# Attention stage of the macaron kernel: start-up memsets, Exp warm-up, and the row-shift hand-off from VectorE to the DMA queue

A Trainium2 kernel in raw Bass, reviewed for correctness before it was run.

## The reference

~~~python
import numpy as np
import jax
import jax.numpy as jnp
def _softmax(x, axis=-1):
    return jax.nn.softmax(x, axis=axis)
def _gelu(x):
    return jax.nn.gelu(x, approximate=True)
def _silu(x):
    return jax.nn.silu(x)
def _sigmoid(x):
    return jax.nn.sigmoid(x)
def _layernorm(x, axis=-1, eps=1e-05):
    m = jnp.mean(x, axis=axis, keepdims=True)
    v = jnp.var(x, axis=axis, keepdims=True)
    return (x - m) / jnp.sqrt(v + eps)
def _scatter_add(tgt, idx, src, axis=0):
    return tgt.at[idx].add(src)
def _segment_sum(src, seg, n):
    return jax.ops.segment_sum(src, seg, n)
kernel_name = 'mk_macaron_d1_jaxref_r4_947964'
def setup_inputs(seed: int=0):
    np.random.seed(seed)
    _w = jnp.asarray
    def _L0_attn_setup():
        import jax, jax.numpy as jnp
        import numpy as np
        B, S, E, H = (2, 512, 256, 16)
        HD = E // H
        def _rope_tables(seq_len, head_dim, dtype=jnp.float32):
            i = jnp.arange(head_dim // 2, dtype=dtype)
            angles = jnp.power(jnp.asarray(10000.0, dtype), 2.0 * i / head_dim)
            theta = jnp.arange(seq_len, dtype=dtype)[:, None] * angles[None, :]
            cos = jnp.cos(theta)[None, :, None, :]
            sin = jnp.sin(theta)[None, :, None, :]
            return (cos, sin)
        def _apply_rope(t, cos, sin):
            tr, ti = (t[..., 0::2], t[..., 1::2])
            out_r = tr * cos - ti * sin
            out_i = tr * sin + ti * cos
            return jnp.stack([out_r, out_i], axis=-1).reshape(t.shape)
        key = jax.random.key(seed)
        ks = jax.random.split(key, 5)
        x = jax.random.normal(ks[0], (B, S, E), dtype=jnp.float32)
        w_q = jax.random.normal(ks[1], (H * HD, E), dtype=jnp.float32) * 0.02
        w_k = jax.random.normal(ks[2], (H * HD, E), dtype=jnp.float32) * 0.02
        w_v = jax.random.normal(ks[3], (H * HD, E), dtype=jnp.float32) * 0.02
        w_o = jax.random.normal(ks[4], (E, H * HD), dtype=jnp.float32) * 0.02
        return {'x': x, 'w_q': w_q, 'w_k': w_k, 'w_v': w_v, 'w_o': w_o}
    _L0_attn_in = _L0_attn_setup()
    def _L0_ffn_setup():
        import jax, jax.numpy as jnp
        import numpy as np
        BLOCK = 16
        _GRID = jnp.array([0.0, 0.5, 1.0, 1.5, 2.0, 3.0, 4.0, 6.0], dtype=jnp.float32)
        _MID = jnp.array([0.25, 0.75, 1.25, 1.75, 2.5, 3.5, 5.0], dtype=jnp.float32)
        def fp4_quant_dequant(x):
            shape = x.shape
            xb = x.reshape(shape[:-1] + (shape[-1] // BLOCK, BLOCK))
            scale = jnp.max(jnp.abs(xb), axis=-1, keepdims=True) / 6.0
            scale = jnp.maximum(scale, jnp.float32(1e-12))
            xn = xb / scale
            idx = jnp.searchsorted(_MID, jnp.abs(xn))
            q = _GRID[idx] * jnp.sign(xn) * scale
            return q.reshape(shape)
        def fp4_linear(x, w):
            xq = fp4_quant_dequant(x)
            wq = fp4_quant_dequant(w)
            return jnp.einsum('bsk,nk->bsn', xq, wq)
        key = jax.random.key(seed)
        k1, k2, k3, k4 = jax.random.split(key, 4)
        H, I = (256, 704)
        x = jax.random.normal(k1, (4, 1024, H), dtype=jnp.float32)
        w_gate = jax.random.normal(k2, (I, H), dtype=jnp.float32) * 0.02
        w_up = jax.random.normal(k3, (I, H), dtype=jnp.float32) * 0.02
        w_down = jax.random.normal(k4, (H, I), dtype=jnp.float32) * 0.02
        return {'x': x, 'w_gate': w_gate, 'w_up': w_up, 'w_down': w_down}
    _L0_ffn_in = _L0_ffn_setup()
    _d = {'L0_attn_x': _L0_attn_in['x'], 'L0_attn_w_q': _L0_attn_in['w_q'], 'L0_attn_w_k': _L0_attn_in['w_k'], 'L0_attn_w_v': _L0_attn_in['w_v'], 'L0_attn_w_o': _L0_attn_in['w_o'], 'L0_ffn_w_gate': _L0_ffn_in['w_gate'], 'L0_ffn_w_up': _L0_ffn_in['w_up'], 'L0_ffn_w_down': _L0_ffn_in['w_down']}
    _x0 = _d['L0_attn_x']
    _d['L0_attn_x'] = jax.random.normal(jax.random.fold_in(jax.random.key(seed), 1), (1, 4096, 256), dtype=_x0.dtype)
    del _x0
    return _d
def reference(L0_attn_x, L0_attn_w_q, L0_attn_w_k, L0_attn_w_v, L0_attn_w_o, L0_ffn_w_gate, L0_ffn_w_up, L0_ffn_w_down):
    def _L0_attn_ref(x, w_q, w_k, w_v, w_o):
        import jax, jax.numpy as jnp
        import numpy as np
        B, S, E, H = (2, 512, 256, 16)
        HD = E // H
        def _rope_tables(seq_len, head_dim, dtype=jnp.float32):
            i = jnp.arange(head_dim // 2, dtype=dtype)
            angles = jnp.power(jnp.asarray(10000.0, dtype), 2.0 * i / head_dim)
            theta = jnp.arange(seq_len, dtype=dtype)[:, None] * angles[None, :]
            cos = jnp.cos(theta)[None, :, None, :]
            sin = jnp.sin(theta)[None, :, None, :]
            return (cos, sin)
        def _apply_rope(t, cos, sin):
            tr, ti = (t[..., 0::2], t[..., 1::2])
            out_r = tr * cos - ti * sin
            out_i = tr * sin + ti * cos
            return jnp.stack([out_r, out_i], axis=-1).reshape(t.shape)
        b, s, _ = x.shape
        q = (x @ w_q.T).reshape(b, s, H, HD)
        k = (x @ w_k.T).reshape(b, s, H, HD)
        v = (x @ w_v.T).reshape(b, s, H, HD)
        cos, sin = _rope_tables(s, HD, x.dtype)
        q = _apply_rope(q, cos, sin)
        k = _apply_rope(k, cos, sin)
        att = jnp.einsum('bqhd,bkhd->bhqk', q, k) / jnp.sqrt(jnp.asarray(HD, x.dtype))
        att = jax.nn.softmax(att, axis=-1)
        y = jnp.einsum('bhqk,bkhd->bqhd', att, v).reshape(b, s, H * HD)
        return y @ w_o.T
    def _L0_ffn_ref(x, w_gate, w_up, w_down):
        import jax, jax.numpy as jnp
        import numpy as np
        BLOCK = 16
        _GRID = jnp.array([0.0, 0.5, 1.0, 1.5, 2.0, 3.0, 4.0, 6.0], dtype=jnp.float32)
        _MID = jnp.array([0.25, 0.75, 1.25, 1.75, 2.5, 3.5, 5.0], dtype=jnp.float32)
        def fp4_quant_dequant(x):
            shape = x.shape
            xb = x.reshape(shape[:-1] + (shape[-1] // BLOCK, BLOCK))
            scale = jnp.max(jnp.abs(xb), axis=-1, keepdims=True) / 6.0
            scale = jnp.maximum(scale, jnp.float32(1e-12))
            xn = xb / scale
            idx = jnp.searchsorted(_MID, jnp.abs(xn))
            q = _GRID[idx] * jnp.sign(xn) * scale
            return q.reshape(shape)
        def fp4_linear(x, w):
            xq = fp4_quant_dequant(x)
            wq = fp4_quant_dequant(w)
            return jnp.einsum('bsk,nk->bsn', xq, wq)
        gate = fp4_linear(x, w_gate)
        y = fp4_linear(x, w_up)
        h = jax.nn.silu(gate) * y
        return fp4_linear(h, w_down)
    x = L0_attn_x
    x = x + 0.5 * _L0_ffn_ref(_layernorm(x, axis=-1), L0_ffn_w_gate, L0_ffn_w_up, L0_ffn_w_down)
    x = x + _L0_attn_ref(_layernorm(x, axis=-1), L0_attn_w_q, L0_attn_w_k, L0_attn_w_v, L0_attn_w_o)
    x = x + 0.5 * _L0_ffn_ref(_layernorm(x, axis=-1), L0_ffn_w_gate, L0_ffn_w_up, L0_ffn_w_down)
    return x
_drawn_inputs = setup_inputs
def setup_inputs(seed=0):
    import zlib
    import numpy as np
    out = dict(_drawn_inputs(seed))
    spreads = {}
    factors = {'L0_attn_w_q': 8.0, 'L0_attn_w_k': 8.0, 'L0_attn_w_v': 8.0, 'L0_attn_w_o': 8.0}
    for name, (base, spread) in spreads.items():
        noise = np.random.default_rng([zlib.crc32(name.encode()), seed]).standard_normal(out[name].shape)
        drawn = base * np.exp(spread * noise) if base else spread * noise
        out[name] = jnp.asarray(drawn.astype(out[name].dtype))
    for name, factor in factors.items():
        out[name] = (out[name] * factor).astype(out[name].dtype)
    return out
~~~

## The kernel before

This version failed with a data race:

~~~text
RaceCondition: Serialization hazard (Pool instruction with Q7 core 0 writing SBUF partitions 96-111 then Pool instruction with Q7 core 6 writing SBUF partitions 96-111): the earlier instruction is Pool instruction #169 and engine Pool is only synchronized with Pool instructions through #168 when the current instruction issues; two Q7 cores both reading, or both writing, the same 16 SBUF partitions at the same time can corrupt data and hang the Pool engine (seen on trn2 hardware). Make the Pool engine wait for the earlier instruction's completion before it issues the current one.
Earlier instruction:
I-2708 :  PL Memset out=[dt.bfloat16@at_keys_set+786432:[[8192, 32], [1, 8192]]] mode=Const constant=16256  update:S[at_init]++1
Current instruction:
I-2709 :  PL Memset out=[dt.bfloat16@at_shift_set:[[32, 128], [1, 32]]] mode=Const constant=0  update:S[at_init]++1
~~~

~~~python
from contextlib import ExitStack
import concourse.bass as bass
from concourse import mybir
F32 = mybir.dt.float32
BF16 = mybir.dt.bfloat16
U32 = mybir.dt.uint32
ALU = mybir.AluOpType
ACT = mybir.ActivationFunctionType
AX = mybir.AxisListType
P = 128
TOK = 4096
E = 256
KE = E // P
NT = TOK // P
HEADS = 16
HD = E // HEADS
INNER = 704
BLOCK = 16
XB = E // BLOCK
HB = INNER // BLOCK
HALF = INNER // 2
WG = 88
NG = INNER // WG
KI = 6
LAST = INNER - 5 * P
EPS = 1e-5
PARTS = [(0, 0), (0, 1), (1, 0), (0, 2), (2, 0), (1, 1)]
ROWS = HD * len(PARTS)
SHIFT = 2
QB = 512
NQB = TOK // QB
QT = QB // P
KT = TOK // P
UNITS = HEADS * NQB
VW = 32
EXPONENT = 0x7F800000
MAGIC = 1.5 * 2.0 ** 22
NUDGE = 1.0 - 2.0 ** -22
class Chain:
    def __init__(self, engine, sem, base=0):
        self.engine, self.sem, self.count = engine, sem, base
    def __call__(self, instruction):
        instruction.then_inc(self.sem, 1)
        self.count = self.count + 1
        self.engine.wait_ge(self.sem, self.count)
def wait(engine, sem, value):
    if not isinstance(value, int) or value > 0:
        engine.wait_ge(sem, value)
def blocks(ap):
    return ap.rearrange("p (b k) -> p b k", k=BLOCK)
def quantise(step, v, src, n, amax, scale, inv, t, e, r):
    def spread(ap):
        return ap.unsqueeze(2).to_broadcast([ap.shape[0], n, BLOCK])
    step(v.tensor_reduce(amax, blocks(src), AX.X, ALU.max, apply_absolute_value=True))
    step(v.tensor_scalar(scale, amax, 1.0 / 6.0, 1e-12, ALU.mult, ALU.max))
    step(v.reciprocal(inv, scale))
    step(v.scalar_tensor_tensor(blocks(t), blocks(src), NUDGE, spread(inv), ALU.mult, ALU.mult))
    step(v.tensor_scalar(e.bitcast(U32), t.bitcast(U32), EXPONENT, None, ALU.bitwise_and))
    step(v.tensor_scalar(e, e, 1.0, MAGIC, ALU.max, ALU.mult))
    step(v.tensor_tensor(t, t, e, ALU.add))
    return v.tensor_tensor(r, t, e, ALU.subtract)
class Layout:
    pass
def memory(nc, ctx):
    m = Layout()
    def sb(name, shape, dt=F32):
        return ctx.enter_context(nc.sbuf_tensor(name, shape, dt))
    m.x = sb("x", [P, NT, E])
    m.ident = sb("ident", [P, P])
    m.w_gu = sb("w_gu", [P, KE, 2 * INNER])
    m.w_dn = sb("w_dn", [P, KI, E])
    m.v = sb("v", [P, KT, HEADS, HD])
    m.y = sb("y", [P, UNITS, QT, HD])
    m.mean = sb("mean", [P, NT, 2])
    m.rstd = sb("rstd", [P, NT])
    return m
def prepare(nc, m, w_gate, w_up, w_down, x_in, ident_in):
    with ExitStack() as ctx:
        def sb(name, shape, dt=F32):
            return ctx.enter_context(nc.sbuf_tensor(name, shape, dt))
        wg = sb("wp_g", [WG, NG, E])
        wu = sb("wp_u", [WG, NG, E])
        wd = sb("wp_d", [P, KE, INNER])
        nb = NG * XB
        amax = sb("wp_amax", [P, nb])
        inv = sb("wp_inv", [P, nb])
        scale = [sb(f"wp_scale{i}", [P, nb]) for i in range(3)]
        t = sb("wp_t", [P, NG * E])
        e = sb("wp_e", [P, NG * E])
        r = sb("wp_r", [P, NG * E])
        ps = ctx.enter_context(nc.psum_tensor("wp_ps", [P, 4, 4 * P], F32))
        s_load = [ctx.enter_context(nc.semaphore(f"wp_load{i}")) for i in range(4)]
        s_x = ctx.enter_context(nc.semaphore("wp_x"))
        s_step = ctx.enter_context(nc.semaphore("wp_step"))
        s_code = ctx.enter_context(nc.semaphore("wp_code"))
        s_quant = ctx.enter_context(nc.semaphore("wp_quant"))
        s_turn = ctx.enter_context(nc.semaphore("wp_turn"))
        s_copy = ctx.enter_context(nc.semaphore("wp_copy"))
        block = ctx.enter_context(nc.Block())
        mats = [(wg, WG, NG * XB), (wu, WG, NG * XB), (wd, P, KE * HB)]
        turns = []
        for g in range(NG):
            for k in range(KE):
                turns.append((0, wg[:, g, k * P:(k + 1) * P], WG, P, m.w_gu[:, k, g * WG:(g + 1) * WG]))
        for g in range(NG):
            for k in range(KE):
                turns.append((1, wu[:, g, k * P:(k + 1) * P], WG, P,
                              m.w_gu[:, k, INNER + g * WG:INNER + (g + 1) * WG]))
        for c in range(KI):
            n = P if c < KI - 1 else LAST
            for o in range(KE):
                turns.append((2, wd[:, o, c * P:c * P + n], P, n, m.w_dn[0:n, c, o * P:(o + 1) * P]))
        @block.sync
        def _(sp):
            sp.dma_start(wg[:], w_gate.rearrange("(g p) k -> p g k", p=WG)).then_inc(s_load[0], 16)
            sp.dma_start(wu[:], w_up.rearrange("(g p) k -> p g k", p=WG)).then_inc(s_load[1], 16)
            sp.dma_start(wd[:], w_down.rearrange("(g p) k -> p g k", p=P)).then_inc(s_load[2], 16)
            sp.dma_start(m.ident[:], ident_in).then_inc(s_load[3], 16)
            sp.dma_start(m.x[:], x_in.rearrange("(t p) k -> p t k", p=P)).then_inc(s_x, 16)
            sp.wait_ge(s_x, 16)
        @block.vector
        def _(v):
            step = Chain(v, s_step)
            for i, (w, rows, n) in enumerate(mats):
                v.wait_ge(s_load[i], 16)
                if i:
                    v.wait_ge(s_quant, i)
                flat = w[:].rearrange("p g k -> p (g k)")
                quantise(step, v, flat, n, amax[0:rows, 0:n], scale[i][0:rows, 0:n],
                         inv[0:rows, 0:n], t[0:rows, 0:n * BLOCK], e[0:rows, 0:n * BLOCK],
                         r[0:rows, 0:n * BLOCK]).then_inc(s_code, 1)
        @block.gpsimd
        def _(g):
            for i, (w, rows, n) in enumerate(mats):
                g.wait_ge(s_code, i + 1)
                g.tensor_tensor(blocks(w[:].rearrange("p g k -> p (g k)")), blocks(r[0:rows, 0:n * BLOCK]),
                                scale[i][0:rows, 0:n].unsqueeze(2).to_broadcast([rows, n, BLOCK]),
                                ALU.mult).then_inc(s_quant, 1)
        @block.tensor
        def _(pe):
            pe.wait_ge(s_load[3], 16)
            for n, (i, src, rows, cols, _) in enumerate(turns):
                pe.wait_ge(s_quant, i + 1)
                if n >= 4:
                    pe.wait_ge(s_copy, n - 3)
                pe.transpose(ps[0:cols, n % 4, 0:rows], src, m.ident[0:rows, 0:rows]).then_inc(s_turn, 1)
        @block.scalar
        def _(a):
            for n, (_, _, rows, cols, dst) in enumerate(turns):
                a.wait_ge(s_turn, n + 1)
                a.copy(dst, ps[0:cols, n % 4, 0:rows]).then_inc(s_copy, 1)
def layernorm_stats(nc, m, name):
    with ExitStack() as ctx:
        stats = ctx.enter_context(nc.sbuf_tensor(name + "_stats", [P, NT, 6], F32))
        root = ctx.enter_context(nc.sbuf_tensor(name + "_root", [P, NT], F32))
        s_step = ctx.enter_context(nc.semaphore(name + "_step"))
        s_var = ctx.enter_context(nc.semaphore(name + "_var"))
        s_root = ctx.enter_context(nc.semaphore(name + "_root"))
        block = ctx.enter_context(nc.Block())
        @block.vector
        def _(v):
            for t in range(NT):
                v.bn_stats(stats[:, t, :], m.x[:, t, :]).then_inc(s_step, 1)
            for t in range(NT):
                v.wait_ge(s_step, t + 1)
                v.bn_aggr(m.mean[:, t, :], stats[:, t, :]).then_inc(s_step, 1)
            v.wait_ge(s_step, 2 * NT)
            v.tensor_scalar(root[:], m.mean[:, :, 1], EPS, None, ALU.add).then_inc(s_var, 1)
            v.wait_ge(s_root, 1)
            v.reciprocal(m.rstd[:], root[:]).then_inc(s_step, 1)
        @block.scalar
        def _(a):
            a.wait_ge(s_var, 1)
            a.activation(root[:], root[:], ACT.Sqrt).then_inc(s_root, 1)
def ffn(nc, m, name, out=None):
    with ExitStack() as ctx:
        def sb(n, shape, dt=F32):
            return ctx.enter_context(nc.sbuf_tensor(f"{name}_{n}", shape, dt))
        def sem(n):
            return ctx.enter_context(nc.semaphore(f"{name}_{n}"))
        xn = sb("xn", [P, E])
        x_t, x_e, x_r, x_q = (sb(n, [P, E]) for n in ("x_t", "x_e", "x_r", "x_q"))
        x_amax, x_inv = sb("x_amax", [P, XB]), sb("x_inv", [P, XB])
        x_scale = sb("x_scale", [P, XB])
        x_turned = sb("x_turned", [P, KE, P])
        silu = sb("silu", [P, INNER])
        h = sb("h", [P, INNER])
        h_t, h_e, h_r, h_q = (sb(n, [P, INNER]) for n in ("h_t", "h_e", "h_r", "h_q"))
        h_amax, h_inv = sb("h_amax", [P, HB]), sb("h_inv", [P, HB])
        h_scale = sb("h_scale", [P, HB])
        h_turned = sb("h_turned", [P, KI, P])
        ps_x = ctx.enter_context(nc.psum_tensor(name + "_ps_x", [P, 512], F32))
        ps_gu = ctx.enter_context(nc.psum_tensor(name + "_ps_gu", [P, 4, 512], F32))
        ps_h = ctx.enter_context(nc.psum_tensor(name + "_ps_h", [P, 2, 512], F32))
        ps_d = ctx.enter_context(nc.psum_tensor(name + "_ps_d", [P, 512], F32))
        s_x_step, s_h_step = sem("x_step"), sem("h_step")
        s_x_codes, s_x_quant, s_x_turn, s_x_copy = (sem("x_" + n) for n in ("codes", "quant", "turn", "copy"))
        s_gu, s_silu, s_h = sem("gu"), sem("silu"), sem("h")
        s_h_codes, s_h_quant, s_h_turn, s_h_copy = (sem("h_" + n) for n in ("codes", "quant", "turn", "copy"))
        s_down, s_added, s_out = sem("down"), sem("added"), sem("out")
        block = ctx.enter_context(nc.Block())
        gate = ps_gu[:, 0:2, 0:HALF]
        up = ps_gu[:, 2:4, 0:HALF]
        @block.vector
        def _(v):
            def x_codes(i):
                step = Chain(v, s_x_step, i * 8)
                wait(v, s_x_quant, i)
                step(v.tensor_scalar(xn[:], m.x[:, i, :], m.mean[:, i, 0:1], m.rstd[:, bass.ds(i, 1)],
                                     ALU.subtract, ALU.mult))
                quantise(step, v, xn[:], XB, x_amax[:], x_scale[:], x_inv[:], x_t[:], x_e[:],
                         x_r[:]).then_inc(s_x_codes, 1)
            def h_codes(i):
                step = Chain(v, s_h_step, i * 7)
                v.wait_ge(s_silu, i + 1)
                v.tensor_tensor(h[:].rearrange("p (a b) -> p a b", a=2), up,
                                silu[:].rearrange("p (a b) -> p a b", a=2), ALU.mult).then_inc(s_h, 1)
                v.wait_ge(s_h, i + 1)
                wait(v, s_h_quant, i)
                quantise(step, v, h[:], HB, h_amax[:], h_scale[:], h_inv[:], h_t[:], h_e[:],
                         h_r[:]).then_inc(s_h_codes, 1)
            def add(i):
                v.wait_ge(s_down, i + 1)
                v.scalar_tensor_tensor(m.x[:, i, :], ps_d[:, 0:E], 0.5, m.x[:, i, :],
                                       ALU.mult, ALU.add).then_inc(s_added, 1)
            x_codes(0)
            x_codes(1)
            h_codes(0)
            x_codes(2)
            with v.Fori(1, NT - 2) as i:
                h_codes(i)
                add(i - 1)
                x_codes(i + 2)
            for i in (NT - 2, NT - 1):
                h_codes(i)
                add(i - 1)
            add(NT - 1)
        @block.gpsimd
        def _(g):
            def scaled(dst, codes, scale, n):
                return g.tensor_tensor(blocks(dst), blocks(codes),
                                       scale.unsqueeze(2).to_broadcast([P, n, BLOCK]), ALU.mult)
            def x_quant(i):
                g.wait_ge(s_x_codes, i + 1)
                wait(g, s_x_turn, i)
                scaled(x_q[:], x_r[:], x_scale[:], XB).then_inc(s_x_quant, 1)
            def h_quant(i):
                g.wait_ge(s_h_codes, i + 1)
                wait(g, s_h_turn, i)
                scaled(h_q[:], h_r[:], h_scale[:], HB).then_inc(s_h_quant, 1)
            x_quant(0)
            x_quant(1)
            h_quant(0)
            x_quant(2)
            with g.Fori(1, NT - 2) as i:
                h_quant(i)
                x_quant(i + 2)
            h_quant(NT - 2)
            h_quant(NT - 1)
        @block.tensor
        def _(pe):
            def turn_x(i):
                pe.wait_ge(s_x_quant, i + 1)
                wait(pe, s_x_copy, i)
                for k in range(KE):
                    mm = pe.transpose(ps_x[:, k * P:(k + 1) * P], x_q[:, k * P:(k + 1) * P], m.ident[:])
                mm.then_inc(s_x_turn, 1)
            def gate_up(i):
                pe.wait_ge(s_x_copy, i + 1)
                wait(pe, s_h, i)
                for c in range(4):
                    for k in range(KE):
                        mm = pe.matmul(ps_gu[:, c, 0:HALF], x_turned[:, k, :],
                                       m.w_gu[:, k, c * HALF:(c + 1) * HALF], start=(k == 0), stop=(k == KE - 1))
                mm.then_inc(s_gu, 1)
            def turn_h(i):
                pe.wait_ge(s_h_quant, i + 1)
                wait(pe, s_h_copy, i)
                for c in range(KI):
                    n = P if c < KI - 1 else LAST
                    mm = pe.transpose(ps_h[0:n, c // 4, (c % 4) * P:(c % 4 + 1) * P],
                                      h_q[:, c * P:c * P + n], m.ident[:])
                mm.then_inc(s_h_turn, 1)
            def down(i):
                pe.wait_ge(s_h_copy, i + 1)
                wait(pe, s_added, i)
                for c in range(KI):
                    n = P if c < KI - 1 else LAST
                    mm = pe.matmul(ps_d[:, 0:E], h_turned[0:n, c, :], m.w_dn[0:n, c, :],
                                   start=(c == 0), stop=(c == KI - 1))
                mm.then_inc(s_down, 1)
            turn_x(0)
            gate_up(0)
            turn_x(1)
            with pe.Fori(1, NT - 1) as i:
                gate_up(i)
                turn_h(i - 1)
                down(i - 1)
                turn_x(i + 1)
            gate_up(NT - 1)
            for i in (NT - 2, NT - 1):
                turn_h(i)
                down(i)
        @block.scalar
        def _(a):
            def copy_x(i):
                a.wait_ge(s_x_turn, i + 1)
                wait(a, s_gu, i)
                a.copy(x_turned[:].rearrange("p k q -> p (k q)"), ps_x[:, 0:E]).then_inc(s_x_copy, 1)
            def silu_gate(i):
                a.wait_ge(s_gu, i + 1)
                wait(a, s_h, i)
                a.activation(silu[:].rearrange("p (a b) -> p a b", a=2), gate, ACT.Silu).then_inc(s_silu, 1)
            def copy_h(i):
                a.wait_ge(s_h_turn, i + 1)
                wait(a, s_down, i)
                a.copy(h_turned[:, 0:4, :].rearrange("p k q -> p (k q)"), ps_h[:, 0, :])
                a.copy(h_turned[:, 4, :], ps_h[:, 1, 0:P])
                a.copy(h_turned[0:LAST, 5, :], ps_h[0:LAST, 1, P:2 * P]).then_inc(s_h_copy, 1)
            copy_x(0)
            silu_gate(0)
            copy_x(1)
            with a.Fori(1, NT - 1) as i:
                silu_gate(i)
                copy_h(i - 1)
                copy_x(i + 1)
            silu_gate(NT - 1)
            copy_h(NT - 2)
            copy_h(NT - 1)
        if out is not None:
            @block.sync
            def _(sp):
                with sp.Fori(0, NT) as i:
                    sp.wait_ge(s_added, i + 1)
                    sp.dma_start(out[i, :, :], m.x[:, i, :]).then_inc(s_out, 16)
                sp.wait_ge(s_out, 16 * NT)
def project(nc, m, wq, wk, wv, cos_in, sin_in, q_stack, k_stack):
    with ExitStack() as ctx:
        def sb(n, shape, dt=F32):
            return ctx.enter_context(nc.sbuf_tensor("pj_" + n, shape, dt))
        def sem(n):
            return ctx.enter_context(nc.semaphore("pj_" + n))
        w_qk = sb("w_qk", [P, 4, KE, E])
        w_v = sb("w_v", [P, KE, E])
        xn = sb("xn", [P, QT, E])
        x_turned = sb("x_turned", [P, KE, QB])
        cos, sin = sb("cos", [P, 2, QB]), sb("sin", [P, 2, QB])
        a_t, b_t = sb("a", [P, 2, QB]), sb("b", [P, 2, QB])
        rot = sb("rot", [P, 2, QB])
        rest = sb("rest", [P, 2, QB])
        part = [sb(f"part{n}", [P, 2, QB], BF16) for n in range(3)]
        ps_x = ctx.enter_context(nc.psum_tensor("pj_ps_x", [P, 2, 512], F32))
        ps_q = ctx.enter_context(nc.psum_tensor("pj_ps_q", [P, 4, 512], F32))
        ps_v = ctx.enter_context(nc.psum_tensor("pj_ps_v", [P, 2, 512], F32))
        s_w, s_table = sem("w"), [sem("table0"), sem("table1")]
        s_norm, s_turn, s_copy, s_v, s_vcopy = sem("norm"), sem("turn"), sem("copy"), sem("v"), sem("vcopy")
        s_qk, s_read, s_prod, s_rot, s_p0, s_r0, s_p1, s_p2 = (
            sem(n) for n in ("qk", "read", "prod", "rot", "p0", "r0", "p1", "p2"))
        s_put = [sem("put0"), sem("put1")]
        block = ctx.enter_context(nc.Block())
        G = E // P
        J = 2 * G
        @block.sync
        def _(sp):
            for n in range(2):
                sp.dma_start(w_qk[:, 2 * n:2 * n + 2, :, :].rearrange("p a k n -> p (a k) n"),
                             (wq, wk)[n].rearrange("a (k p) n -> p (a k) n", p=P)).then_inc(s_w, 16)
            sp.dma_start(w_v[:], wv.rearrange("(k p) n -> p k n", p=P)).then_inc(s_w, 16)
            for c in range(2):
                for table, src in ((cos, cos_in), (sin, sin_in)):
                    sp.dma_start(table[:, c, :], src[:, c, :]).then_inc(s_table[c], 16)
            with sp.Fori(0, NQB // 2) as pair:
                for r in range(2):
                    c = 2 * pair + r
                    for j in range(J):
                        n = J * c + j
                        sp.wait_ge(s_p2, n + 1)
                        stack = q_stack if j % 2 == 0 else k_stack
                        for b, which in enumerate(PARTS):
                            src = part[which[j % 2]][:, j % 2, :]
                            sp.dma_start(stack[c, j // 2, b, :, :, :],
                                         src).then_inc(s_put[j % 2], 16)
            for n in range(2):
                sp.wait_ge(s_put[n], 16 * 6 * G * NQB)
        @block.gpsimd
        def _(g):
            def chunk(c, r):
                for j in range(J):
                    n = J * c + j
                    b = j % 2
                    g.wait_ge(s_prod, n + 1)
                    wait(g, s_p1, n - 1)
                    g.tensor_tensor(rot[:, b, :], a_t[:, b, :], b_t[:, b, :], ALU.add).then_inc(s_rot, 1)
                    g.wait_ge(s_p0, n + 1)
                    g.tensor_tensor(rest[:, b, :], rot[:, b, :], part[0][:, b, :], ALU.subtract).then_inc(s_r0, 1)
                    g.wait_ge(s_p1, n + 1)
                    g.tensor_tensor(part[2][:, b, :], rest[:, b, :], part[1][:, b, :],
                                    ALU.subtract).then_inc(s_p2, 1)
            for c in range(2):
                chunk(c, c)
            with g.Fori(1, NQB // 2) as pair:
                for r in range(2):
                    chunk(2 * pair + r, r)
        @block.tensor
        def _(pe):
            pe.wait_ge(s_w, 48)
            def chunk(c):
                for t in range(QT):
                    n = QT * c + t
                    pe.wait_ge(s_norm, n + 1)
                    wait(pe, s_copy, n - 1)
                    for k in range(KE):
                        mm = pe.transpose(ps_x[:, t % 2, k * P:(k + 1) * P], xn[:, t, k * P:(k + 1) * P],
                                          m.ident[:])
                    mm.then_inc(s_turn, 1)
                for t in range(QT):
                    n = QT * c + t
                    pe.wait_ge(s_copy, n + 1)
                    wait(pe, s_vcopy, n - 1)
                    for k in range(KE):
                        mm = pe.matmul(ps_v[:, t % 2, 0:E], x_turned[:, k, t * P:(t + 1) * P], w_v[:, k, :],
                                       start=(k == 0), stop=(k == KE - 1))
                    mm.then_inc(s_v, 1)
                for j in range(J):
                    n = J * c + j
                    wait(pe, s_prod, n - 1)
                    g = j // 2
                    for s in range(2):
                        for k in range(KE):
                            mm = pe.matmul(ps_q[:, 2 * (j % 2) + s, :],
                                           w_qk[:, 2 * (j % 2) + s, k, g * P:(g + 1) * P],
                                           x_turned[:, k, :], start=(k == 0), stop=(k == KE - 1))
                    mm.then_inc(s_qk, 1)
            chunk(0)
            with pe.Fori(1, NQB) as c:
                chunk(c)
        @block.vector
        def _(v):
            def normalise(c):
                wait(v, s_turn, QT * c)
                for t in range(QT):
                    i = QT * c + t
                    v.tensor_scalar(xn[:, t, :], m.x[:, i, :], m.mean[:, i, 0:1], m.rstd[:, bass.ds(i, 1)],
                                    ALU.subtract, ALU.mult).then_inc(s_norm, 1)
            def rotate(c, r, pair):
                v.wait_ge(s_table[r], 32 * (pair + 1))
                for j in range(J):
                    n = J * c + j
                    b = j % 2
                    v.wait_ge(s_qk, n + 1)
                    wait(v, s_rot, n - 1)
                    v.tensor_tensor(a_t[:, b, :], ps_q[:, 2 * b, :], cos[:, r, :], ALU.mult)
                    v.tensor_tensor(b_t[:, b, :], ps_q[:, 2 * b + 1, :], sin[:, r, :], ALU.mult).then_inc(s_prod, 1)
            normalise(0)
            rotate(0, 0, 0)
            normalise(1)
            rotate(1, 1, 0)
            with v.Fori(1, NQB // 2) as pair:
                for r in range(2):
                    normalise(2 * pair + r)
                    rotate(2 * pair + r, r, pair)
        @block.scalar
        def _(a):
            def chunk(c, r, pair):
                for t in range(QT):
                    n = QT * c + t
                    a.wait_ge(s_turn, n + 1)
                    if t == 0:
                        wait(a, s_qk, J * c)
                        wait(a, s_v, QT * c)
                    a.copy(x_turned[:, :, t * P:(t + 1) * P],
                           ps_x[:, t % 2, 0:E].rearrange("p (k q) -> p k q", k=KE)).then_inc(s_copy, 1)
                for t in range(QT):
                    n = QT * c + t
                    a.wait_ge(s_v, n + 1)
                    a.copy(m.v[:, n, :, :].rearrange("p h d -> p (h d)"), ps_v[:, t % 2, 0:E]).then_inc(s_vcopy, 1)
                for j in range(J):
                    n = J * c + j
                    b = j % 2
                    a.wait_ge(s_rot, n + 1)
                    wait(a, s_put[b], 16 * 6 * (G * c + j // 2))
                    a.copy(part[0][:, b, :], rot[:, b, :]).then_inc(s_p0, 1)
                    a.wait_ge(s_r0, n + 1)
                    a.copy(part[1][:, b, :], rest[:, b, :]).then_inc(s_p1, 1)
                if r is not None:
                    a.wait_ge(s_prod, J * (c + 1))
                    for table, src in ((cos, cos_in), (sin, sin_in)):
                        a.dma_start(table[:, r, :], src[:, c + 2, :]).then_inc(s_table[r], 16)
            chunk(0, 0, 0)
            chunk(1, 1, 0)
            with a.Fori(1, NQB // 2 - 1) as pair:
                for r in range(2):
                    chunk(2 * pair + r, r, pair)
            for c in (NQB - 2, NQB - 1):
                chunk(c, None, None)
def attend(nc, m, sel_in, q_stack, k_stack):
    with ExitStack() as ctx:
        def sb(n, shape, dt=F32):
            return ctx.enter_context(nc.sbuf_tensor("at_" + n, shape, dt))
        def sem(n):
            return ctx.enter_context(nc.semaphore("at_" + n))
        keys = sb("keys", [P, 2, TOK], BF16)
        q_max = sb("q_max", [P, 2, QB], BF16)
        q_exp = sb("q_exp", [P, 2, QB], BF16)
        vh = sb("vh", [P, 2, KT, VW])
        probs = sb("probs", [P, 8, QB])
        maxes = sb("maxes", [P, QT, 4])
        neg = sb("neg", [P, QT])
        shift = sb("shift", [P, 32], BF16)
        shift_t = sb("shift_t", [P, 2, 32], BF16)
        sums = sb("sums", [P, QB])
        sel = sb("sel", [P, HD + 1])
        inv = sb("inv", [P, QT])
        ps_max = ctx.enter_context(nc.psum_tensor("at_ps_max", [P, 2, 1024], F32))
        ps_exp = ctx.enter_context(nc.psum_tensor("at_ps_exp", [P, 2, 512], F32))
        ps_sum = ctx.enter_context(nc.psum_tensor("at_ps_sum", [P, 512], F32))
        ps_out = ctx.enter_context(nc.psum_tensor("at_ps_out", [P, 512], F32))
        out_ps = ps_out[:, 0:QT * 32].rearrange("p (i d) -> p i d", d=32)
        s_init, s_sel = sem("init"), sem("sel")
        s_keys = [sem("keys0"), sem("keys1")]
        s_q_max = [sem("q_max0"), sem("q_max1")]
        s_q_exp = [sem("q_exp0"), sem("q_exp1")]
        s_scored, s_reduced = sem("scored"), sem("reduced")
        s_shift, s_step = sem("shift"), sem("step")
        s_shifted = sem("shifted")
        s_exp = sem("exp")
        s_weighted = sem("weighted")
        s_inv = sem("inv")
        s_sums, s_turned, s_y = sem("sums"), sem("turned"), sem("y")
        s_vh, s_vh_one = sem("vh"), sem("vh_one")
        block = ctx.enter_context(nc.Block())
        PAIRS = 16
        GROUPS = KT // 4
        @block.sync
        def _(sp):
            sp.dma_start(sel[:], sel_in).then_inc(s_sel, 16)
            def load_keys(h, slot):
                sp.dma_start(keys[0:ROWS, slot, :], k_stack[h]).then_inc(s_keys[slot], 16)
            def load_q(buffer, sems, u, slot):
                sp.dma_start(buffer[0:ROWS, slot, :], q_stack[u]).then_inc(sems[slot], 16)
            def put_shift(u, slot):
                sp.wait_ge(s_shift, u + 1)
                for b in range(4):
                    sp.dma_start(q_exp[ROWS:ROWS + SHIFT, slot, :]
                                 .rearrange("s (i q) -> s i q", i=QT)[:, :, 32 * b:32 * b + 32],
                                 shift_t[32 * b:32 * b + SHIFT * QT, slot, :]).then_inc(s_q_exp[slot], 16)
            def step(h, j, slot, last=False):
                u = NQB * h + j
                r = j % 2
                if j == 1 and not last:
                    wait(sp, s_shifted, KT * NQB * h)
                    load_keys(h + 1, 1 - slot)
                if not (last and j >= NQB - 3):
                    sp.wait_ge(s_scored, PAIRS * (u + 2))
                    load_q(q_max, s_q_max, u + 3, (r + 1) % 2)
                if not (last and j == NQB - 1):
                    wait(sp, s_shifted, KT * u)
                    load_q(q_exp, s_q_exp, u + 1, (r + 1) % 2)
                    put_shift(u + 1, (r + 1) % 2)
            load_keys(0, 0)
            for u in range(2):
                load_q(q_max, s_q_max, u, u)
            sp.wait_ge(s_scored, PAIRS)
            load_q(q_max, s_q_max, 2, 0)
            load_q(q_exp, s_q_exp, 0, 0)
            put_shift(0, 0)
            for j in range(NQB):
                step(0, j, 0)
            with sp.Fori(0, HEADS // 2 - 1) as pair:
                for slot in (1, 0):
                    for j in range(NQB):
                        step(2 * pair + 2 - slot, j, slot)
            for j in range(NQB):
                step(HEADS - 1, j, 1, last=True)
        @block.gpsimd
        def _(g):
            g.memset(keys[ROWS:P, :, :], 1.0).then_inc(s_init, 1)
            g.memset(shift[:], 0.0).then_inc(s_init, 1)
            for slot in range(2):
                g.memset(vh[:, slot, :, HD:HD + 1], 1.0).then_inc(s_vh_one, 1)
                g.memset(vh[:, slot, :, HD + 1:VW], 0.0).then_inc(s_vh_one, 1)
            for slot in range(2):
                g.tensor_copy(vh[:, slot, :, 0:HD], m.v[:, :, slot, :]).then_inc(s_vh, 1)
            with g.Fori(1, HEADS // 2) as pair:
                for slot in range(2):
                    h = 2 * pair + slot
                    g.wait_ge(s_weighted, GROUPS * NQB * (h - 1))
                    g.tensor_copy(vh[:, slot, :, 0:HD],
                                  m.v[:, :, h, :]).then_inc(s_vh, 1)
        @block.tensor
        def _(pe):
            def score(u, n, slot, key_slot):
                i, c = n // 8, n % 8
                pair = n // 2
                if n % 2 == 0:
                    wait(pe, s_reduced, PAIRS * u + pair - 1)
                mm = pe.matmul(ps_max[:, pair % 2, (n % 2) * 512:(n % 2 + 1) * 512],
                               q_max[0:ROWS, slot, i * P:(i + 1) * P],
                               keys[0:ROWS, key_slot, c * 512:(c + 1) * 512], start=True, stop=True)
                if n % 2:
                    mm.then_inc(s_scored, 1)
            def shifted(u, t, slot, key_slot):
                pe.wait_ge(s_exp, KT * u + t + 1)
                pe.matmul(ps_exp[:, t % 2, :], keys[0:ROWS + SHIFT, key_slot, t * P:(t + 1) * P],
                          q_exp[0:ROWS + SHIFT, slot, :], start=True, stop=True).then_inc(s_shifted, 1)
            def weigh(u, g, vslot):
                pe.wait_ge(s_exp, KT * u + 4 * g + 4 + 2)
                if g == 0:
                    wait(pe, s_sums, u)
                for q in range(4):
                    t = 4 * g + q
                    mm = pe.matmul(ps_sum[32 * q:32 * q + VW, :], vh[:, vslot, t, :], probs[:, t % 8, :],
                                   start=(g == 0), stop=(g == GROUPS - 1), tile_position=(0, 32 * q))
                mm.then_inc(s_weighted, 1)
            def finish(u):
                pe.wait_ge(s_sums, u + 1)
                wait(pe, s_y, u)
                for i in range(QT):
                    mm = pe.matmul(out_ps[:, i, 0:HD + 1], sums[:, i * P:(i + 1) * P], sel[:],
                                   start=True, stop=True)
                mm.then_inc(s_turned, 1)
            def step(h, u, r, k, uses, next_k=None, next_keys=None):
                pe.wait_ge(s_vh, h + 1)
                pe.wait_ge(s_q_exp[r], 80 * (uses + 1))
                if next_keys is not None:
                    pe.wait_ge(s_q_max[r], 16 * (uses + 2))
                    pe.wait_ge(s_keys[next_k], 16 * next_keys)
                for g in range(GROUPS):
                    for q in range(4):
                        if g < GROUPS - 1 and next_keys is not None:
                            score(u + 2, 4 * g + q, r, next_k)
                        shifted(u, 4 * g + q, r, k)
                    if g:
                        weigh(u, g - 1, k)
                weigh(u, GROUPS - 1, k)
                if next_keys is not None:
                    for q in range(4):
                        score(u + 2, 4 * (GROUPS - 1) + q, r, next_k)
                finish(u)
            pe.wait_ge(s_sel, 16)
            pe.wait_ge(s_init, 2)
            pe.wait_ge(s_keys[0], 16)
            for u in range(2):
                pe.wait_ge(s_q_max[u], 16)
                for n in range(2 * PAIRS):
                    score(u, n, u, 0)
            def head(h, k, half, last=False):
                with pe.Fori(0, NQB // 2 - 1) as j:
                    for r in range(2):
                        step(h, NQB * h + 2 * j + r, r, k, (NQB // 2) * h + j, k, half + 1)
                for r in range(2):
                    uses = (NQB // 2) * h + NQB // 2 - 1
                    if last:
                        step(h, NQB * h + NQB - 2 + r, r, k, uses)
                    else:
                        step(h, NQB * h + NQB - 2 + r, r, k, uses, 1 - k, half + k + 1)
            pe.wait_ge(s_vh_one, 4)
            with pe.Fori(0, HEADS // 2 - 1) as half:
                for k in range(2):
                    head(2 * half + k, k, half)
            half = HEADS // 2 - 1
            head(2 * half, 0, half)
            head(2 * half + 1, 1, half, last=True)
        @block.scalar
        def _(a):
            a.wait_ge(s_init, 2)
            a.activation(sums[:, 0:8], shift[:, 0:8], ACT.Exp).then_inc(s_exp, 2)
            def unit(u):
                for t in range(KT):
                    a.wait_ge(s_shifted, KT * u + t + 1)
                    if t % 4 == 0:
                        wait(a, s_weighted, GROUPS * u + t // 4 - 1)
                    a.activation(probs[:, t % 8, :], ps_exp[:, t % 2, :], ACT.Exp, scale=0.25).then_inc(s_exp, 1)
                a.wait_ge(s_weighted, GROUPS * (u + 1))
                wait(a, s_turned, u)
                a.copy(sums[:], ps_sum[:]).then_inc(s_sums, 1)
            unit(0)
            with a.Fori(1, UNITS) as u:
                unit(u)
        @block.vector
        def _(v):
            v.wait_ge(s_init, 2)
            def maximum(u, slot, before):
                step = Chain(v, s_step, 4 * u)
                for n in range(PAIRS):
                    v.wait_ge(s_scored, PAIRS * u + n + 1)
                    v.tensor_reduce(maxes[:, n // 4, n % 4:n % 4 + 1], ps_max[:, n % 2, :], AX.X,
                                    ALU.max).then_inc(s_reduced, 1)
                v.wait_ge(s_reduced, PAIRS * (u + 1))
                step(v.tensor_reduce(neg[:], maxes[:], AX.X, ALU.max, negate=True))
                step(v.tensor_copy(shift[:, 0:QT], neg[:]))
                step(v.tensor_tensor(shift[:, QT:2 * QT], neg[:], shift[:, 0:QT], ALU.subtract))
                if not isinstance(before, int) or before > 0:
                    v.wait_ge(s_q_exp[slot], 80 * before)
                step(v.transpose(shift_t[:, slot, :], shift[:]))
            def result(u):
                v.wait_ge(s_turned, u + 1)
                v.reciprocal(inv[:], out_ps[:, :, HD]).then_inc(s_inv, 1)
                v.wait_ge(s_inv, u + 1)
                v.tensor_tensor(m.y[:, u, :, :], out_ps[:, :, 0:HD],
                                inv[:].unsqueeze(2).to_broadcast([P, QT, HD]), ALU.mult).then_inc(s_y, 1)
            for u in range(2):
                maximum(u, u, 0)
            with v.Fori(1, UNITS // 2) as pair:
                for r in range(2):
                    maximum(2 * pair + r, r, pair)
                    result(2 * pair + r - 2)
            result(UNITS - 2)
            result(UNITS - 1)
def add_attention(nc, m, wo):
    with ExitStack() as ctx:
        def sb(n, shape, dt=F32):
            return ctx.enter_context(nc.sbuf_tensor("wo_" + n, shape, dt))
        def sem(n):
            return ctx.enter_context(nc.semaphore("wo_" + n))
        w = sb("w", [P, KE, E])
        tile = sb("tile", [P, QT, HEADS, HD])
        turned = sb("turned", [P, QT, KE * P])
        ps_t = ctx.enter_context(nc.psum_tensor("wo_ps_t", [P, QT, 512], F32))
        ps_o = ctx.enter_context(nc.psum_tensor("wo_ps_o", [P, QT, 512], F32))
        s_w, s_tile, s_turn, s_copy, s_out, s_add = (sem(n) for n in ("w", "tile", "turn", "copy", "out", "add"))
        block = ctx.enter_context(nc.Block())
        y = m.y[:].rearrange("p (h c) i d -> p h c i d", c=NQB)
        @block.sync
        def _(sp):
            sp.dma_start(w[:], wo.rearrange("(k p) n -> p k n", p=P)).then_inc(s_w, 16)
        @block.tensor
        def _(pe):
            def chunk(c):
                for i in range(QT):
                    n = QT * c + i
                    pe.wait_ge(s_tile, n + 1)
                    wait(pe, s_copy, n - QT + 1)
                    for k in range(KE):
                        mm = pe.transpose(ps_t[:, i, k * P:(k + 1) * P],
                                          tile[:, i, :, :].rearrange("p h d -> p (h d)")[:, k * P:(k + 1) * P],
                                          m.ident[:])
                    mm.then_inc(s_turn, 1)
                for i in range(QT):
                    n = QT * c + i
                    pe.wait_ge(s_copy, n + 1)
                    wait(pe, s_add, n - QT + 1)
                    for k in range(KE):
                        mm = pe.matmul(ps_o[:, i, 0:E], turned[:, i, k * P:(k + 1) * P], w[:, k, :],
                                       start=(k == 0), stop=(k == KE - 1))
                    mm.then_inc(s_out, 1)
            pe.wait_ge(s_w, 16)
            chunk(0)
            with pe.Fori(1, NQB) as c:
                chunk(c)
        @block.scalar
        def _(a):
            def chunk(c):
                for i in range(QT):
                    n = QT * c + i
                    a.wait_ge(s_turn, n + 1)
                    wait(a, s_out, n - QT + 1)
                    a.copy(turned[:, i, :], ps_t[:, i, 0:E]).then_inc(s_copy, 1)
            chunk(0)
            with a.Fori(1, NQB) as c:
                chunk(c)
        @block.gpsimd
        def _(g):
            def chunk(c):
                for i in range(QT):
                    n = QT * c + i
                    wait(g, s_turn, n - QT + 1)
                    g.tensor_copy(tile[:, i, :, :], y[:, :, c, i, :]).then_inc(s_tile, 1)
            chunk(0)
            with g.Fori(1, NQB) as c:
                chunk(c)
        @block.vector
        def _(v):
            def chunk(c):
                for i in range(QT):
                    n = QT * c + i
                    v.wait_ge(s_out, n + 1)
                    v.tensor_tensor(m.x[:, n, :], ps_o[:, i, 0:E], m.x[:, n, :], ALU.add).then_inc(s_add, 1)
            with v.Fori(0, NQB) as c:
                chunk(c)
def macaron(nc, x, w_gate, w_up, w_down, wq, wk, wv, wo, cos, sin, ident, sel, out):
    q_stack = nc.dram_tensor("q_stack", [UNITS, ROWS, QB], BF16).ap()
    k_stack = nc.dram_tensor("k_stack", [HEADS, ROWS, TOK], BF16).ap()
    with ExitStack() as ctx:
        m = memory(nc, ctx)
        prepare(nc, m, w_gate, w_up, w_down, x, ident)
        layernorm_stats(nc, m, "ln1")
        ffn(nc, m, "ffn1")
        layernorm_stats(nc, m, "ln2")
        project(nc, m, wq, wk, wv, cos, sin,
                q_stack.rearrange("(g h c) (b d) q -> c g b h d q", c=NQB, d=HD, h=P // HD),
                k_stack.rearrange("(g h) (b d) (c q) -> c g b h d q", q=QB, d=HD, h=P // HD))
        attend(nc, m, sel, q_stack, k_stack)
        add_attention(nc, m, wo)
        layernorm_stats(nc, m, "ln3")
        ffn(nc, m, "ffn2", out.rearrange("(t p) k -> t p k", p=P))
def kernel(**inputs):
    import numpy as np
    import concourse.bacc as bacc
    from concourse.bass_utils import run_bass_kernel_spmd
    def w(name):
        return np.asarray(inputs["L0_" + name])
    angles = np.power(np.float32(10000.0), np.float32(2.0) * np.arange(HD // 2, dtype=np.float32) / np.float32(HD))
    theta = np.repeat(np.arange(TOK, dtype=np.float32)[None, :] * angles[:, None], 2, axis=0)
    sign = np.where(np.arange(HD) % 2 == 0, -1.0, 1.0).astype(np.float32)[:, None]
    cos = np.tile(np.cos(theta), (P // HD, 1)).reshape(P, NQB, QB)
    sin = np.tile(np.sin(theta) * sign, (P // HD, 1)).reshape(P, NQB, QB)
    sel = np.tile(np.eye(VW, HD + 1, dtype=np.float32), (P // VW, 1))
    swap = np.arange(E) ^ 1
    def with_swapped(a):
        return np.stack([a.T, a[swap].T])
    arrays = {
        "x": w("attn_x").reshape(TOK, E),
        "w_gate": w("ffn_w_gate"), "w_up": w("ffn_w_up"), "w_down": w("ffn_w_down"),
        "wq": with_swapped(w("attn_w_q")), "wk": with_swapped(w("attn_w_k")),
        "wv": w("attn_w_v").T, "wo": w("attn_w_o").T,
        "cos": cos, "sin": sin, "ident": np.eye(P, dtype=np.float32), "sel": sel,
    }
    arrays = {n: np.ascontiguousarray(a) for n, a in arrays.items()}
    nc = bacc.Bacc("TRN2", target_bir_lowering=False, num_devices=1)
    args = {n: nc.dram_tensor("in_" + n, a.shape, mybir.dt.from_np(a.dtype), kind="ExternalInput").ap()
            for n, a in arrays.items()}
    out = nc.dram_tensor("out", (TOK, E), F32, kind="ExternalOutput").ap()
    macaron(nc, out=out, **args)
    r = run_bass_kernel_spmd(nc, [{"in_" + n: a for n, a in arrays.items()}], core_ids=[0])
    return r.results[0]["out"].reshape(1, TOK, E)
~~~

## The change

The change orders the two GpSimd start-up memsets, because the keys memset runs partitions 96-127 on other Q7 cores than a 128-partition memset does. The Exp warm-up now reads the constant `sel` table, so ScalarE no longer touches `shift` and needs only the `sel` load. The transposed row shift signals `s_shift`, the semaphore that the sync engine waits on before copying the shift rows into `q_exp`. The VectorE chain is renumbered to three steps a unit.

~~~diff
--- before.py
+++ after.py
@@ -574,8 +574,9 @@
                 step(HEADS - 1, j, 1, last=True)
         @block.gpsimd
         def _(g):
             g.memset(keys[ROWS:P, :, :], 1.0).then_inc(s_init, 1)
+            g.wait_ge(s_init, 1)
             g.memset(shift[:], 0.0).then_inc(s_init, 1)
             for slot in range(2):
                 g.memset(vh[:, slot, :, HD:HD + 1], 1.0).then_inc(s_vh_one, 1)
                 g.memset(vh[:, slot, :, HD + 1:VW], 0.0).then_inc(s_vh_one, 1)
@@ -662,10 +663,10 @@
             head(2 * half, 0, half)
             head(2 * half + 1, 1, half, last=True)
         @block.scalar
         def _(a):
-            a.wait_ge(s_init, 2)
-            a.activation(sums[:, 0:8], shift[:, 0:8], ACT.Exp).then_inc(s_exp, 2)
+            a.wait_ge(s_sel, 16)
+            a.activation(sums[:, 0:HD], sel[:, 0:HD], ACT.Exp).then_inc(s_exp, 2)
             def unit(u):
                 for t in range(KT):
                     a.wait_ge(s_shifted, KT * u + t + 1)
                     if t % 4 == 0:
@@ -680,9 +681,9 @@
         @block.vector
         def _(v):
             v.wait_ge(s_init, 2)
             def maximum(u, slot, before):
-                step = Chain(v, s_step, 4 * u)
+                step = Chain(v, s_step, 3 * u)
                 for n in range(PAIRS):
                     v.wait_ge(s_scored, PAIRS * u + n + 1)
                     v.tensor_reduce(maxes[:, n // 4, n % 4:n % 4 + 1], ps_max[:, n % 2, :], AX.X,
                                     ALU.max).then_inc(s_reduced, 1)
@@ -691,9 +692,9 @@
                 step(v.tensor_copy(shift[:, 0:QT], neg[:]))
                 step(v.tensor_tensor(shift[:, QT:2 * QT], neg[:], shift[:, 0:QT], ALU.subtract))
                 if not isinstance(before, int) or before > 0:
                     v.wait_ge(s_q_exp[slot], 80 * before)
-                step(v.transpose(shift_t[:, slot, :], shift[:]))
+                v.transpose(shift_t[:, slot, :], shift[:]).then_inc(s_shift, 1)
             def result(u):
                 v.wait_ge(s_turned, u + 1)
                 v.reciprocal(inv[:], out_ps[:, :, HD]).then_inc(s_inv, 1)
                 v.wait_ge(s_inv, u + 1)
~~~

## The check

The check is the build for the chip, then a run in the instruction-level simulator with its race detector on. The run must end, and the outputs must be finite and agree with the reference within bounds. The ways it can end:

A. it passes
B. a data race: two accesses to the same memory (SBUF, PSUM or DRAM) that nothing orders, a PSUM bank conflict among them
C. a semaphore race: a wait that different increments can meet, or an increment or clear that is not ordered with a wait and can change what the wait sees
D. deadlock or hang: instructions wait on each other for ever, whether the build finds the cycle, the simulator stops, or the run times out
E. NaN or inf turns up in an output or on the way
F. wrong values: finite, but they differ from the reference by more than the check allows
G. a read of memory that was never written or still holds another tile's data, or an access out of bounds
H. the build refuses the kernel: no space, an operand or instruction that the hardware rules do not allow, or a check of the builder such as low-precision accumulation
I. the chip stops the program with an error

## The review, before the run

The earlier run stopped at the second Pool memset of `attend`. The blocks before it were therefore simulated without a race. The rest of `attend`, then `add_attention`, `ln3` and `ffn2`, is unproven.

**Pool memsets.** `keys[ROWS:P]` covers partitions 96-127 through cores 0 and 1, while the `shift` memset reaches 96-111 through core 6. `g.wait_ge(s_init, 1)` sits between them, and only the first memset can have raised `s_init` by then. Every later Pool instruction in `attend` starts at partition 0 with 128 rows, so cores and partitions agree.

**Warm-up.** ScalarE waits `s_sel` 16, reads `sel`, writes `sums[:, 0:HD]`, and adds 2 to `s_exp`. Reading `shift` here would have been unordered against VectorE's writes; that is gone. `sel` is never rewritten.

**`s_shift` and `s_step`.** The chain now has three steps, with base `3 * u`: 1-3 for unit 0, 4-6 for unit 1. The transpose gives one `s_shift` per unit, and `put_shift(u)` waits `u + 1`. The last wait is 128 against 128 increments. The third step has been waited for before the transpose reads `shift`. The next unit writes `shift` only after waiting `s_reduced` from later VectorE instructions.

**`q_exp` and `shift_t`.** Each use adds 16 + 4·16 = 80. TensorE waits `80 * (uses + 1)`. VectorE waits `80 * before` before overwriting a slot. `load_q` for unit u+1 follows `s_shifted >= KT*u`, so unit u-1 has finished with that slot, and its 80 had already been consumed. No partial total can satisfy a wait.

**`q_max` and `keys`.** Unit u+3 loads after `s_scored >= 16(u+2)`, which frees unit u+1. Head h+1's keys load after `s_shifted >= 256h`. The counts `half + 1` and `half + k + 1` match the loads per slot for both parities.

**PSUM.** 4 + 2 + 1 + 1 = 8 banks.
- `ps_max`: pair G waits `s_reduced >= G-1`, so pair G-2 has been read.
- `ps_exp`: t waits `KT*u + t + 1`; with the initial 2, that means exp t-2 is done.
- `ps_sum`: group 0 waits `s_sums >= u`. The four interleaved groups lie in different quadrants, which the Trainium skill's PSUM page calls independent.
- `ps_out`: `finish(u)` waits `s_y >= u`. Its four matmuls share a bank but none accumulates.

**`probs`, `vh`, `sums`.** Eight probability slots are guarded by `GROUPS*u + t//4 - 1`. `vh` for head h waits `64(h-1)`, so head h-2 is finished. `sums` waits `s_turned >= u`.

**Deadlock.** TensorE step u needs q_exp(u) and q_max(u+2), both issued in sync step u-1. That step needs unit u scored (TensorE step u-2), unit u-2 shifted (step u-2), and max(u). VectorE runs max(u) after result(u-3), which needs `finish(u-3)`. Nothing points forward. At the tail, `finish(127)` needs result(126), which needs only `finish(126)`.

**Layout and uninitialised reads.** The 32×32 block transpose puts hi rows at 32b+0..3 and lo rows at 32b+4..7. The copy to `[2, 4, 32]` lands query i·128+32b+c correctly. All 32 `vh` columns and all 32 `shift` columns are written before use. `(h c) i d` in `add_attention` matches unit 8h+c.

**`add_attention`, `ffn2`.** Slot reuse waits `n - QT + 1` for each four-deep buffer. `ffn2` repeats `ffn1` plus an output loop that waits `s_added` per tile and 512 at the end.

**Numerics.** Six bf16 products give near-fp32 scores. The hi and lo shift leaves only a small common factor, which the normalisation cancels. FP4 ties are handled by `NUDGE`. The RoPE angles reach about 1.3e7, so one ulp of difference between the host `np.power` and the reference's power would change the rotation.

The least trusted place is that host table, together with the FP4 bins in `ffn2`, since no output has been compared yet. Next comes the five-DMA count on `s_q_exp`.

A 0.72, B 0.08, C 0.03, D 0.04, E 0.01, F 0.08, G 0.02, H 0.01, I 0.01
Forecast: A

## The result

The version passed the check.

## Why

**Pool memsets.** The earlier run decides this one. It stopped at the `shift` memset, because Pool was "only synchronized with Pool instructions through #168" and the keys memset was #169. `keys[ROWS:P]` starts at partition 96, so by the message core 0 writes 96-111. The 128-partition `shift` memset writes 96-111 from core 6. The added `g.wait_ge(s_init, 1)` stands between them, and no other instruction can have raised `s_init` to 1. The later Pool instructions in `attend` start at partition 0 with 128 rows, so each core stays on its own 16 partitions.

**The shift hand-off.** The sync engine runs `sp.wait_ge(s_shift, u + 1)` before it copies the shift rows. In the version before, the transpose went through `Chain(v, s_step, ...)` and raised `s_step`, and no printed line raised `s_shift`. In code order, sync would wait in `put_shift(0, 0)` and TensorE would wait in its first `step` at `pe.wait_ge(s_q_exp[r], 80 * (uses + 1))`, where only 16 of 80 could arrive. VectorE would finish `maximum` for units 0 and 1 and then wait on `s_scored` for unit 2's scores, which TensorE issues in that blocked `step`. That hang is read from the code (not run); the Pool race came first. Now `.then_inc(s_shift, 1)` sits on the transpose, which gives 128 increments for 128 units.

**The renumbered chain.** Three steps remain, with base `3 * u`: unit 0 waits 1, 2, 3 and unit 1 waits 4, 5, 6. With base `4 * u` left in place, unit 1's first step would bring `s_step` to 4 and wait for 5. VectorE alone raises it, so it would hang (not run).

**`shift` and `shift_t`.**
- VectorE no longer waits directly for the transpose. The next unit rewrites `shift` only after `v.wait_ge(s_reduced, PAIRS * (u + 1))`, whose newest increments come from VectorE reductions placed after that transpose.
- `v.wait_ge(s_q_exp[slot], 80 * before)` protects `shift_t`. One use adds 16 from `load_q` and 4·16 from `put_shift`.
- Unit 2's load into slot 0 waits `s_shifted` at 32. That needs all of unit 0, which itself waited for 80, so its 16 cannot stand in for a missing part of unit 0's 80.

**Warm-up.** The old warm-up read `shift` after `s_init` 2, and VectorE's writes of `shift` for units 0 and 1 did not depend on ScalarE. That was a second unordered pair (not run). Now it reads `sel`, which is loaded under `s_sel` and never rewritten. Its increment of 2 on `s_exp` is needed. `shifted` waits `KT * u + t + 1`, so exponentials through t-2 are done and a `ps_exp` slot is free. `weigh` adds the same 2 to its threshold.

**PSUM and ring buffers.** The groups in `ps_sum` sit in four separate 32-partition quadrants, so their `start` flags do not disturb one another. Group g of `probs` waits for group g-2 to be consumed. The full run met no race or conflict in any of these.

**What is not settled.** The four edits arrived together, and no run leaves one out. Only the Pool wait is tied to an observed failure. The numerical margin is not printed. The RoPE table and the FP4 bins came out close enough, but by how much is unknown.

## On a chip

The simulator pass does not show that the values stay inside the bounds on silicon. The Trainium skill's page on ScalarE activation LUTs reports a measured `exp` error of up to 165 ULP, and small upstream differences could move values across FP4 bin edges in `ffn2`. No chip run is shown.

## The review in hindsight

The forecast was right. The steps that decided it were the count of `s_shift` increments against waits, the 16 + 4·16 = 80 on `s_q_exp`, and the check that only the first memset can satisfy `g.wait_ge(s_init, 1)`. The review also saw that the old warm-up read of `shift` was unordered.

One omission is real though harmless. "The transpose gives one `s_shift` per unit" is right for the new code. It does not say that the version before had no producer for that semaphore and, read from the code, would have hung with its races cured. Listing every declared semaphore with its increments in the old code would have shown it.

The two places given least trust, the host RoPE table with the FP4 bins and the five-DMA count, both held.

## What to carry to other kernels

A reported race may be only the first fault on the path. Before rerunning a fixed kernel, list each semaphore with all its increments and all its waits, since a wait with no producer may stand behind the reported line. When an instruction leaves a counted chain for another semaphore, renumber the chain's base and check again that something still orders the next reuse of its operands.
